# A change to a kernel

A Trainium2 kernel in raw Bass. Each change is traced through the code before it is run; then its result is given, and at the end why.

## The inputs

From the reference program:

~~~python
kernel_name = 'mk_audio_tower_d1_tok_audfeat256_r4_925321'
~~~

The reference program's inputs, by name, type and shape:

~~~text
x: float32 [128, 64, 750]
L0_tok_w: float32 [1, 64]
L0_tok_b: float32 [1]
L0_attn_w_qkv: float32 [192, 64]
L0_attn_b_qkv: float32 [192]
L0_attn_w_proj: float32 [64, 64]
L0_attn_b_proj: float32 [64]
L0_attn_scale: float32 []
L0_attn_riem_scale: float32 []
L0_attn_grassman_scale: float32 []
L0_attn_bn_gamma: float32 [24]
L0_attn_bn_beta: float32 [24]
L0_attn_bn_mean: float32 [24]
L0_attn_bn_var: float32 [24]
L0_attn_conv_w: float32 [8, 24]
L0_attn_conv_b: float32 [8]
L0_ffn_route_id: int32 [64]
L0_ffn_Wi: float32 [128, 64]
L0_ffn_bi: float32 [128]
L0_ffn_Wr: float32 [2, 16, 128, 128]
L0_ffn_br: float32 [2, 16, 128]
L0_ffn_Ws: float32 [2, 1, 128, 128]
L0_ffn_bs: float32 [2, 1, 128]
L0_ffn_Wo: float32 [64, 128]
L0_ffn_bo: float32 [64]
~~~

## The kernel

This version passes the check below. Parts that the changes do not touch are left out, as marked.

~~~python
from contextlib import ExitStack
import numpy as np
import concourse.bass as bass
import concourse.mybir as mybir
F32 = mybir.dt.float32
BF16 = mybir.dt.bfloat16
I32 = mybir.dt.int32
ALU = mybir.AluOpType
ACT = mybir.ActivationFunctionType
AX = mybir.AxisListType
B, C, T = 128, 64, 750
WIN = 8
N = (T + WIN - 1) // WIN
NP = 96
TP = N * WIN
H, D = 8, 8
PAIRS = B // 2
NT, NTAU = 6, 12
HID, EXP, LAYERS = 128, 16, 2
GP = 16
NG = PAIRS // GP
CP = 4
NCH = PAIRS // CP
HALF = TP // 2
LN_EPS = 1e-5
# ... lines 26 to 32 stand in the diff
        pool_step = ctx.enter_context(sem("pool_step"))
        dve_step = ctx.enter_context(sem("dve_step"))
        act_step = ctx.enter_context(sem("act_step"))
        pe_step = ctx.enter_context(sem("pe_step"))
        upper = ctx.enter_context(nc.sbuf_tensor("upper", [128, 1], F32))
        mask4 = ctx.enter_context(nc.sbuf_tensor("mask4", [128, 4], F32))
# ... lines 39 to 43 left out
        w_in = ctx.enter_context(nc.sbuf_tensor("w_in", [128, 6, 64], F32))
        wr_in = ctx.enter_context(nc.sbuf_tensor("wr_in", [128, 34, 128], F32))
        wi_in = ctx.enter_context(nc.sbuf_tensor("wi_in", [128, 64], F32))
# ... lines 47 to 51 left out
        ps_t = ctx.enter_context(nc.psum_tensor("ps_t", [128, 4, 512], F32))
# ... lines 53 to 56 left out
        def _(sp):
            def load(dst, src):
                sp.dma_start(dst, src).then_inc(param_in, 16)
# ... lines 60 to 96 left out
            sp.wait_ge(param_in, 16 * len(LOADS))
        n_loads = len(LOADS)
        @block.gpsimd
        def _(pool):
            done = 0
            def step(ins):
                nonlocal done
                done += 1
                ins.then_inc(pool_step, 1)
                pool.wait_ge(pool_step, done)
# ... lines 107 to 122 left out
                                    pattern=[[-8, 16]], channel_multiplier=1))
            step(pool.affine_select(out=m, in_=m, compare_op=ALU.is_ge, fill=0.0, base=7,
                                    pattern=[[8, 16]], channel_multiplier=-1))
            diagonal(k["delta_q"][:], 0, [[-8, 16], [-1, 8]], 1)
            for part in range(3):
                diagonal(k["pair_sel"][32 * part:32 * part + 32], 0, [[-2, GP], [-1, 2], [0, 64]], 1)
# ... lines 129 to 134 stand in the diff
        @block.vector
        def _(dve):
            done = 0
            def step(ins):
                nonlocal done
                done += 1
                ins.then_inc(dve_step, 1)
                dve.wait_ge(dve_step, done)
# ... lines 143 to 166 left out
            step(dve.tensor_scalar(k["score_w"][:], k["score_w"][:], tokw[:, 0:1], None, ALU.mult))
# ... lines 168 to 181 left out
                    step(dve.tensor_copy(k["w_bd"][q, s, q], ps_t[q, 0, s * 128 + 64 * b:s * 128 + 64 * b + 64]))
# ... lines 183 to 188 left out
                step(dve.tensor_copy(k["wi_bd"][q, b, :], ps_t[q, 1, 0:128]))
            step(dve.tensor_copy(k["wo_t"][:], ps_t[:, 1, 128:192]))
            step(dve.tensor_copy(k["ffn_bias"][:, 0:35], ps_t[:, 1, 192:227]))
            for l in range(LAYERS):
                dve.wait_ge(pe_step, 3)
                step(dve.tensor_tensor(shared_t[:, l, :], ps_t[:, 2, l * 128:l * 128 + 128], k["ident"][:], ALU.add))
# ... lines 195 to 215 left out
        def _(pe):
            pe.wait_ge(param_in, 16 * n_loads)
            pe.wait_ge(pool_step, marks["pool"])
            for s in range(4):
                mm = pe.transpose(ps_t[0:64, 0, s * 128:s * 128 + 128], w_in[:, s, :], k["ident"][:])
            mm = pe.transpose(ps_t[0:64, 1, 0:128], wi_in[:, :], k["ident"][:])
            for s in range(4):
                mm = pe.matmul(ps_t[64:128, 0, s * 128:s * 128 + 128], w_in[:, s, :], k["ident"][:], start=True, stop=True)
            mm.then_inc(pe_step, 1)
            pe.matmul(ps_t[64:128, 1, 0:128], wi_in[:, :], k["ident"][:], start=True, stop=True)
            pe.transpose(ps_t[:, 1, 128:192], wo_in[:, :], k["ident"][0:64, 0:64])
            pe.transpose(ps_t[:, 1, 192:227], bias_in[0:35, :], k["ident"][0:35, 0:35]).then_inc(pe_step, 1)
            for l in range(LAYERS):
                mm = pe.transpose(ps_t[:, 2, l * 128:l * 128 + 128], wr_in[:, 32 + l, :], k["ident"][:])
            mm.then_inc(pe_step, 1)
            for n in range(8):
                if n == 0:
                    pe.wait_ge(dve_step, marks["weights out"])
                if n >= 2:
                    pe.wait_ge(dve_step, marks["shared out"] + 4 * (n - 1))
# ... lines 236 to 246 stand in the diff
        scores_out = ctx.enter_context(sem("scores_out"))
        shifted = ctx.enter_context(sem("shifted"))
        exps = ctx.enter_context(sem("exps"))
        dve_step = ctx.enter_context(sem("dve_step"))
# ... lines 251 to 258 stand in the diff
        parts = ctx.enter_context(nc.sbuf_tensor("parts", [96, TP], BF16))
        prod = ctx.enter_context(nc.sbuf_tensor("prod", [128, 2, TP], F32))
# ... lines 261 to 300 stand in the diff
                act.activation(soft[:].rearrange("p w k -> p (w k)").rearrange("p (a t) -> p a t", a=2),
                               ps_score[:, :, 0:HALF], ACT.Identity, bias=k["tok_bias"][:, 0:1]).then_inc(scores_out, 1)
                act.wait_ge(shifted, g + 1)
# ... lines 304 to 358 stand in the diff
        pads = ctx.enter_context(sem("pads"))
        mean_done = ctx.enter_context(sem("mean_done"))
        centered = ctx.enter_context(sem("centered"))
        squared = ctx.enter_context(sem("squared"))
        var_done = ctx.enter_context(sem("var_done"))
        std_done = ctx.enter_context(sem("std_done"))
        rstd_done = ctx.enter_context(sem("rstd_done"))
        xn_done = ctx.enter_context(sem("xn_done"))
        qk_done = ctx.enter_context(sem("qk_done"))
        qk_out = ctx.enter_context(sem("qk_out"))
        tok_done = ctx.enter_context(sem("tok_done"))
        tok_out = ctx.enter_context(sem("tok_out"))
        gram_done = ctx.enter_context(sem("gram_done"))
        gram_out = ctx.enter_context(sem("gram_out"))
        stored = [ctx.enter_context(sem(f"stored{a}")) for a in range(2)]
        xc = ctx.enter_context(nc.sbuf_tensor("xc", [128, 2, CP, NP], F32))
        sq = ctx.enter_context(nc.sbuf_tensor("sq_ln", [128, 2, CP, NP], F32))
        rstd = ctx.enter_context(nc.sbuf_tensor("rstd", [128, 2, CP, NP], F32))
        xn = ctx.enter_context(nc.sbuf_tensor("xn", [128, 2, CP, NP], F32))
        tok = ctx.enter_context(nc.sbuf_tensor("tok", [96, 2, CP, 2, 192], F32))
        ps_mean = ctx.enter_context(nc.psum_tensor("ps_mean", [128, 512], F32))
        ps_var = ctx.enter_context(nc.psum_tensor("ps_var", [128, 512], F32))
        ps_qk = ctx.enter_context(nc.psum_tensor("ps_qk", [128, 2, 512], F32))
        ps_tok = ctx.enter_context(nc.psum_tensor("ps_tok", [96, 2, 512], F32))
        ps_gram = ctx.enter_context(nc.psum_tensor("ps_gram", [128, 512], F32))
        block = ctx.enter_context(nc.Block())
        W = CP * NP
        def flat(view):
            return view.rearrange("p r m -> p (r m)")
        @block.sync
        def _(sp):
            def store(c, a):
                sp.wait_ge(tok_out, CP * (c + 1))
                sp.dma_start(v_dram[bass.ds(c * 2 * CP, 2 * CP)].rearrange("b m f -> m b f"),
                             tok[:, a].rearrange("p r b f -> p (r b) f")[:, :, 128:192]).then_inc(stored[a], 16)
                sp.dma_start(top_dram[bass.ds(c * 2 * CP, 2 * CP)].rearrange("b m f -> m b f"),
                             tok[0:8, a].rearrange("p r b f -> p (r b) f")[:, :, 0:128]).then_inc(stored[a], 16)
            with sp.Fori(0, (NCH) // 2) as twice:
                c = twice * 2
                store(c, 0)
                store(c + 1, 1)
            for a in range(2):
# ... lines 401 to 473 stand in the diff
    with ExitStack() as ctx:
        top_in = ctx.enter_context(sem("top_in"))
        aug_zero = ctx.enter_context(sem("aug_zero"))
        turned = ctx.enter_context(sem("turned"))
        dve_step = ctx.enter_context(sem("dve_step"))
        roots = ctx.enter_context(sem("roots"))
        m_turned = ctx.enter_context(sem("m_turned"))
        aug = ctx.enter_context(nc.sbuf_tensor("aug", [128, KH, D, 2 * D], F32))
        top = ctx.enter_context(nc.sbuf_tensor("top", [128, D, KH, D], F32))
        rows = ctx.enter_context(nc.sbuf_tensor("head_rows", [128, KH, D, D], F32))
# ... lines 484 to 493 left out
        ps_turn = ctx.enter_context(nc.psum_tensor("ps_turn", [128, 8, 512], F32))
# ... lines 495 to 497 left out
        def _(sp):
            sp.dma_start(top[:].rearrange("p n k d -> p (n k d)"), top_dram.rearrange("b m f -> b (m f)")).then_inc(top_in, 16)
# ... lines 500 to 506 left out
        def _(act):
            act.wait_ge(dve_step, DIAG_STEP)
            act.activation(rs[:], diag[:], ACT.Sqrt).then_inc(roots, 1)
        @block.vector
        def _(dve):
            done = 0
            def step(ins):
                nonlocal done
                done += 1
                ins.then_inc(dve_step, 1)
                dve.wait_ge(dve_step, done)
# ... lines 518 to 594 left out
def attend(nc, q_cm, k_cm, m_t, o_cm, v_dram, k):
    sem = nc.semaphore
    N2 = 2 * N
    with ExitStack() as ctx:
# ... lines 599 to 611 left out
        sq = sb("sq", [128, 6, 2 * N2])
# ... lines 613 to 619 left out
        ps_dot = ctx.enter_context(nc.psum_tensor("ps_dot", [128, 2, 512], F32))
        ps_a = ctx.enter_context(nc.psum_tensor("ps_a", [128, 3, 512], F32))
        ps_x = ctx.enter_context(nc.psum_tensor("ps_x", [128, 512], F32))
        ps_b = ctx.enter_context(nc.psum_tensor("ps_b", [128, 512], F32))
        ps_o = ctx.enter_context(nc.psum_tensor("ps_o", [128, 512], F32))
# ... lines 625 to 713 left out
            def step(i, a, has_prev, has_next):
                prev = i - 1
                pe.wait_ge(s["q_ready"], i + 1)
                pe.wait_ge(s["keys_ready"], 3 * (i + 1))
                pe.wait_ge(s["turned_ready"], i + 1)
                for g in range(6):
                    j, mi = divmod(g, 2)
                    if has_prev or g >= 2:
                        pe.wait_ge(s["squared"], 6 * i + g - 1)
                    for t in (2 * j, 2 * j + 1):
                        mm = pe.matmul(ps_dot[:, g % 2, N2 * (t % 2):N2 * (t % 2) + N2],
                                       k_blk[:, a, mi * NT + t].rearrange("p k h m -> p (k h m)"), q_z[:, a, :], start=True, stop=True)
                    mm.then_inc(s["dots_done"], 1)
                    if has_prev and g == 0:
                        soft(prev, 1 - a, 0)
                    if has_prev and g == 2:
                        soft(prev, 1 - a, 1)
                    if has_next and g == 3:
                        turn_keys(i + 1, 1 - a)
                if has_prev:
                    pe.wait_ge(s["sub_done"], prev + 1)
                for j in range(3):
                    for t in (2 * j, 2 * j + 1):
                        mm = pe.matmul(ps_a[:, j, N2 * (t % 2):N2 * (t % 2) + N2], k_mix[:, a, t].rearrange("p q o m -> p (q o m)"),
                                       q_z[:, a, :], start=(t % 2 == 0), stop=False, skip_group_check=True)
                    if j == 2:
                        mm.then_inc(s["keys_used"], 1)
                    for mi in range(2):
                        pe.wait_ge(s["squared"], 6 * i + 2 * j + mi + 1)
                        mm = pe.matmul(ps_a[64 * mi:64 * mi + 64, j, 0:2 * N2], k["mix_w"][:], sq[:, 2 * j + mi, :],
                                       start=False, stop=True, skip_group_check=True)
                mm.then_inc(s["mixed"], 1)
                if has_prev:
                    soft(prev, 1 - a, 2)
# ... lines 748 to 766 left out
            def step(i, a, has_prev, has_next):
                for g in range(6):
                    if has_prev and g == 0:
                        act.wait_ge(s["mixed"], i)
                    act.wait_ge(s["dots_done"], 6 * i + g + 1)
                    act.activation(sq[:, g, :], ps_dot[:, g % 2, 0:2 * N2], ACT.Square).then_inc(s["squared"], 1)
                    if has_prev and g == 2:
                        shift_out(i - 1)
                    if has_next and g == 3:
                        turned_out(i + 1, 1 - a)
                if has_prev:
                    exps(i - 1)
# ... lines 779 to 783 left out
        def _(dve):
# ... lines 785 to 802 left out
            def output(i):
# ... lines 804 to 806 left out
                dve.tensor_tensor(o_cm[:, span(i, 1), 0:N].rearrange("p i n -> p (i n)"), ps_o[:, 0:N], inv[:], ALU.mult).then_inc(s["out_done"], 1)
            def shifted(prev, first=False):
                dve.wait_ge(s["max_out"], prev + 1)
                dve.wait_ge(s["av_done"], prev)
                dve.tensor_tensor(prob[:].rearrange("p (j t) n -> p j t n", t=2), ps_a[:, :, 0:2 * N2].rearrange("p j (t n) -> p j t n", t=2),
                                  shift[:].unsqueeze(1).unsqueeze(1).broadcast_to([128, 3, 2, N2]), ALU.subtract).then_inc(s["sub_done"], 1)
            def sums_of(prev):
                dve.wait_ge(s["exp_done"], prev + 1)
                dve.tensor_reduce(sums[:, 0, :], prob[:, 0:4, :].rearrange("p t n -> p n t"), AX.X, ALU.add)
                dve.tensor_tensor(sums[:, 1, :], prob[:, 4, :], prob[:, 5, :], ALU.add).then_inc(s["sum_done"], 1)
            def step(i, a, has_prev, has_next):
                if has_prev:
                    maxima(i - 1)
                if has_next:
                    queries(i + 1, 1 - a)
                if has_prev:
                    shifted(i - 1)
                    if has_prev == "two":
                        output(i - 2)
                    sums_of(i - 1)
# ... lines 827 to 842 left out
def feed_forward(nc, tokens, o_cm, out, k):
    sem = nc.semaphore
    with ExitStack() as ctx:
# ... lines 846 to 848 left out
        stored = [ctx.enter_context(sem(f"out_stored{a}")) for a in range(2)]
        def sb(name, shape):
            return ctx.enter_context(nc.sbuf_tensor(name, shape, F32))
        h1 = sb("h1", [128, 2, CP, N])
        xc = sb("f_xc", [128, 2, CP, N])
        sq = sb("f_sq", [128, 2, CP, N])
        rstd = sb("f_rstd", [128, 2, CP, N])
        xn = sb("f_xn", [128, 2, CP, N])
        hid = sb("hid", [128, 3, CP, 2, N])
        w_sel = sb("w_sel", [128, 2, CP, LAYERS, HID + 1])
        rows = sb("rows", [N, 2, CP, 2 * C])
        ps = ctx.enter_context(nc.psum_tensor("ps_f", [128, 8, 512], F32))
        block = ctx.enter_context(nc.Block())
        W = CP * N
        def flat(view):
            return view.rearrange("p r m -> p (r m)")
# ... lines 865 to 871 stand in the diff
                c = twice * 2
                store(c, 0)
                store(c + 1, 1)
            for a in range(2):
                sp.wait_ge(stored[a], 16 * NCH // 2)
        @block.gpsimd
        def _(pool):
            def select(c, a):
                if not (isinstance(c, int) and c < 2):
                    pool.wait_ge(s["lay_out"], 2 * CP * (c - 1))
                for r in range(CP):
                    e = pool.value_load(k["route"][0:1, span(c * CP + r, 1)], min_val=0, max_val=EXP)
                    pool.tensor_copy(w_sel[:, a, r].rearrange("p l f -> p (l f)"),
                                     k["ffn_w"][:, bass.ds(e, 1)].rearrange("p e l f -> p (e l f)")).then_inc(s["sel_done"], 1)
            select(0, 0)
            select(1, 1)
            with pool.Fori(1, (NCH) // 2) as twice:
                c = twice * 2
                select(c, 0)
# ... lines 891 to 976 stand in the diff
            return ctx.enter_context(nc.sbuf_tensor(name, shape, dt))
        k = {
            "ident": sb("ident", [128, 128]), "ident_g": sb("ident_g", [128, 4, 128]),
            "score_w": sb("score_w", [128, GP, 32]), "pair_sel": sb("pair_sel", [96, GP, 128], BF16),
            "mean_w": sb("mean_w", [128, 128]), "w_bd": sb("w_bd", [128, 4, 128]), "w_tok": sb("w_tok", [128, 2, 192]),
            "wi_bd": sb("wi_bd", [128, 2, HID]), "wo_t": sb("wo_t", [128, C]), "mask16": sb("mask16", [128, 16]),
            "delta_q": sb("delta_q", [128, 16, 8]), "delta": sb("delta", [128, 8]), "hmask": sb("hmask", [128, 8]),
            "conv1": sb("conv1", [128, 8]), "mix_w": sb("mix_w", [128, 64]), "conv_const": sb("conv_const", [128, 1]),
            "vmask": sb("vmask", [128, NT, H]), "den_w": sb("den_w", [128, 2, 64]), "tok_bias": sb("tok_bias", [32, 1]),
            "qkv_bias": sb("qkv_bias", [128, 3]), "proj_bias": sb("proj_bias", [128, 1]), "ln_eps": sb("ln_eps", [128, 1]),
            "bias_row": sb("bias_row", [96, 2, 192]), "bo_row": sb("bo_row", [N, 2, C]),
            "ffn_w": sb("ffn_w", [128, EXP + 1, LAYERS, HID + 1]), "ffn_bias": sb("ffn_bias", [128, 35]),
            "route_in": sb("route_in", [1, PAIRS], I32), "route": sb("route", [1, PAIRS], I32),
        }
# ... lines 991 to 998 stand in the diff
                project(nc, tokens, q_cm, k_cm, gram, v_dram, top_dram, k)
                orthogonalise(nc, gram, m_t, top_dram, k)
            attend(nc, q_cm, k_cm, m_t, q_cm, v_dram, k)
            feed_forward(nc, tokens, q_cm, out, k)
_PARAMS = {
    "tok_w": "L0_tok_w", "tok_b": "L0_tok_b", "w_qkv": "L0_attn_w_qkv", "b_qkv": "L0_attn_b_qkv", "w_proj": "L0_attn_w_proj",
# ... lines 1005 to 1029 left out
~~~

## The check

Each version is built for the chip and then run in the instruction-level simulator with its race detector on. The run must end, and the outputs must be finite and agree with the reference within bounds. A version can fail by a data race, a semaphore race, a deadlock, NaN or inf, wrong values, a read of memory that it has not written, or a refusal by the build. The simulator fills memory that was never written with NaN and refuses most reads of bytes that still belong to an earlier tile.

## Change 1, to the kernel above

~~~diff
--- before.py
+++ after.py
@@ -26,7 +26,7 @@
 BN_EPS = 1e-5
 def raw(ap, offset, pattern):
     return bass.AP(ap.tensor, offset, pattern)
-def constants(nc, sb, p, k):
+def constants(nc, p, x_g, x_in, k):
     sem = nc.semaphore
     with ExitStack() as ctx:
         param_in = ctx.enter_context(sem("param_in"))
@@ -129,6 +129,8 @@
             marks["pool"] = done
         @block.scalar
         def _(act):
+            for g in range(2):
+                load_group(act, p["x"], x_g, x_in, g, g)
             act.wait_ge(dve_step, 2)
             act.activation(bn_rows[:, 3, :], bn_rows[:, 3, :], ACT.Sqrt).then_inc(act_step, 1)
             act.activation(bn_col[:, :, 1], bn_col[:, :, 1], ACT.Sqrt).then_inc(act_step, 1)
@@ -236,11 +238,16 @@
                 for q in range(4):
                     mm = pe.transpose(ps_t[:, 3 if n % 2 else 0, q * 128:q * 128 + 128], wr_in[:, 4 * n + q, :], k["ident"][:])
                 mm.then_inc(pe_step, 1)
-def pool_windows(nc, x, tokens, k):
+GROUP_LOADS = GP // 4
+def load_group(eng, x, x_g, x_in, g, a):
+    rows = x.rearrange("b f t -> (b f) t").rearrange("(n p) t -> p n t", p=128)
+    for q in range(GROUP_LOADS):
+        at = g * GP + 4 * q
+        eng.dma_start(x_g[:, a, 4 * q:4 * q + 4, 0:T],
+                      rows[:, slice(at, at + 4) if isinstance(g, int) else bass.ds(at, 4), :]).then_inc(x_in[a], 16)
+def pool_windows(nc, x, x_g, x_in, tokens, k):
     sem = nc.semaphore
-    rows = x.rearrange("b f t -> (b f) t").rearrange("(n p) t -> p n t", p=128)
     with ExitStack() as ctx:
-        x_in = [ctx.enter_context(sem(f"x_in{a}")) for a in range(2)]
         x_used = ctx.enter_context(sem("x_used"))
         pad_zero = ctx.enter_context(sem("pad_zero"))
         scores_done = ctx.enter_context(sem("scores_done"))
@@ -251,8 +258,6 @@
         weights_done = ctx.enter_context(sem("weights_done"))
         spread_done = ctx.enter_context(sem("spread_done"))
         spread_used = ctx.enter_context(sem("spread_used"))
-        prod_done = ctx.enter_context(sem("prod_done"))
-        x_g = ctx.enter_context(nc.sbuf_tensor("x_g", [128, 2, GP, TP], F32))
         soft = ctx.enter_context(nc.sbuf_tensor("soft", [32, N, WIN], F32))
         rest = ctx.enter_context(nc.sbuf_tensor("rest", [32, TP], F32))
         stat = ctx.enter_context(nc.sbuf_tensor("stat", [32, 2, N], F32))
@@ -261,40 +266,48 @@
         ps_score = ctx.enter_context(nc.psum_tensor("ps_score", [32, 2, 512], F32))
         ps_spread = ctx.enter_context(nc.psum_tensor("ps_spread", [128, 4, 512], F32))
         block = ctx.enter_context(nc.Block())
-        LOADS_G = GP // 4
         @block.sync
         def _(sp):
-            with sp.Fori(0, (NG) // 2) as twice:
-                g = twice * 2
+            with sp.Fori(1, NG // 2) as n:
                 for a in range(2):
-                    sp.wait_ge(x_used, (g + a + 1) * 1)
-                    for q in range(LOADS_G):
-                        sp.dma_start(x_g[:, a, 4 * q:4 * q + 4, 0:T],
-                                     rows[:, bass.ds((g + a) * GP + 4 * q, 4), :]).then_inc(x_in[a], 16)
+                    sp.wait_ge(x_used, 2 * n + a - 1)
+                    load_group(sp, x, x_g, x_in, 2 * n + a, a)
+        def groups(eng, group):
+            with eng.Fori(0, NG // 2 - 1) as n:
+                group(2 * n, 0, n, True)
+                group(2 * n + 1, 1, n, True)
+            group(NG - 2, 0, NG // 2 - 1, True)
+            group(NG - 1, 1, NG // 2 - 1, False)
         @block.tensor
         def _(pe):
-            with pe.Fori(0, (NG) // 2) as twice:
-                g = twice * 2
-                for a in range(2):
-                    pe.wait_ge(x_in[a], (twice + 1) * 16 * LOADS_G)
-                    pe.wait_ge(pad_zero, 1)
-                    pe.wait_ge(scores_out, g + a + 1)
+            def score(a, n):
+                for half in range(2):
+                    mm = pe.matmul(ps_score[:, half, 0:HALF], k["score_w"][:, n, :], x_g[:, a, n, half * HALF:half * HALF + HALF],
+                                   start=(n == 0), stop=(n == GP - 1))
+                return mm
+            def group(g, a, twin, has_next):
+                if has_next:
+                    pe.wait_ge(x_in[1 - a], (twin + (1 if a else 0) + 1) * 16 * GROUP_LOADS)
+                    pe.wait_ge(scores_out, g + 1)
+                pe.wait_ge(weights_done, g + 1)
+                for n in range(GP):
+                    pe.wait_ge(spread_used, g * GP + n + 1)
                     for half in range(2):
-                        for n in range(GP):
-                            mm = pe.matmul(ps_score[:, half, 0:HALF], k["score_w"][:, n, :],
-                                           x_g[:, a, n, half * HALF:half * HALF + HALF],
-                                           start=(n == 0), stop=(n == GP - 1))
+                        mm = pe.matmul(ps_spread[:, 2 * (n % 2) + half, 0:HALF], k["pair_sel"][:, n, :],
+                                       parts[:, half * HALF:half * HALF + HALF], start=True, stop=True)
+                    mm.then_inc(spread_done, 1)
+                    if has_next:
+                        mm = score(1 - a, n)
+                if has_next:
                     mm.then_inc(scores_done, 1)
-                    pe.wait_ge(weights_done, g + a + 1)
-                    for n in range(GP):
-                        pe.wait_ge(spread_used, (g + a) * GP + n + 1)
-                        for half in range(2):
-                            mm = pe.matmul(ps_spread[:, 2 * (n % 2) + half, 0:HALF], k["pair_sel"][:, n, :],
-                                           parts[:, half * HALF:half * HALF + HALF], start=True, stop=True)
-                        mm.then_inc(spread_done, 1)
+            pe.wait_ge(x_in[0], 16 * GROUP_LOADS)
+            pe.wait_ge(pad_zero, 1)
+            for n in range(GP):
+                mm = score(0, n)
+            mm.then_inc(scores_done, 1)
+            groups(pe, group)
         @block.scalar
         def _(act):
-            act.sem_inc(scores_out, 1)
             with act.Fori(0, NG) as g:
                 act.wait_ge(scores_done, g + 1)
                 act.wait_ge(weights_done, g)
@@ -304,55 +317,61 @@
                 act.activation(soft[:], soft[:], ACT.Exp).then_inc(exps, 1)
         @block.vector
         def _(dve):
+            def softmax(i):
+                def step(n, ins):
+                    ins.then_inc(dve_step, 1)
+                    dve.wait_ge(dve_step, i * 8 + n)
+                def over(view):
+                    return view.unsqueeze(2).broadcast_to([32, N, WIN])
+                dve.wait_ge(scores_out, i + 1)
+                step(1, dve.tensor_reduce(stat[:, 0, :], soft[:], AX.X, ALU.max))
+                dve.tensor_tensor(soft[:], soft[:], over(stat[:, 0, :]), ALU.subtract).then_inc(shifted, 1)
+                dve.wait_ge(exps, i + 1)
+                step(2, dve.tensor_reduce(stat[:, 0, :], soft[:], AX.X, ALU.add))
+                step(3, dve.reciprocal(stat[:, 1, :], stat[:, 0, :]))
+                step(4, dve.tensor_tensor(soft[:], soft[:], over(stat[:, 1, :]), ALU.mult))
+                flat = soft[:].rearrange("p w k -> p (w k)")
+                dve.wait_ge(spread_done, i * GP)
+                step(5, dve.tensor_copy(parts[0:32, :], flat))
+                step(6, dve.tensor_tensor(rest[:], flat, parts[0:32, :], ALU.subtract))
+                step(7, dve.tensor_copy(parts[32:64, :], rest[:]))
+                step(8, dve.tensor_tensor(flat, rest[:], parts[32:64, :], ALU.subtract))
+                dve.tensor_copy(parts[64:96, :], flat).then_inc(weights_done, 1)
+            def group(g, a, twin, has_next):
+                for n in range(GP):
+                    dve.wait_ge(spread_done, g * GP + n + 1)
+                    dve.tensor_tensor(prod[:, n % 2, :].rearrange("p (a t) -> p a t", a=2),
+                                      x_g[:, a, n, :].rearrange("p (a t) -> p a t", a=2),
+                                      ps_spread[:, 2 * (n % 2):2 * (n % 2) + 2, 0:HALF], ALU.mult).then_inc(spread_used, 1)
+                    dve.wait_ge(spread_used, g * GP + n + 3)
+                    at = slice(g * GP + n, g * GP + n + 1) if isinstance(g, int) else bass.ds(g * GP + n, 1)
+                    dve.tensor_reduce(tokens[:, at, 0:N], prod[:, n % 2, :].rearrange("p (w k) -> p w k", k=WIN), AX.X, ALU.add)
+                dve.sem_inc(x_used, 1)
+                if has_next:
+                    softmax(g + 1)
             dve.memset(x_g[:, :, :, T:TP], 0.0).then_inc(pad_zero, 1)
-            dve.sem_inc(x_used, 2)
             dve.sem_inc(spread_used, 2)
-            with dve.Fori(0, (NG) // 2) as twice:
-                g = twice * 2
-                for a in range(2):
-                    i = g + a
-                    def step(n, ins):
-                        ins.then_inc(dve_step, 1)
-                        dve.wait_ge(dve_step, i * 8 + n)
-                    def over(view):
-                        return view.unsqueeze(2).broadcast_to([32, N, WIN])
-                    dve.wait_ge(scores_out, i + 2)
-                    step(1, dve.tensor_reduce(stat[:, 0, :], soft[:], AX.X, ALU.max))
-                    dve.tensor_tensor(soft[:], soft[:], over(stat[:, 0, :]), ALU.subtract).then_inc(shifted, 1)
-                    dve.wait_ge(exps, i + 1)
-                    step(2, dve.tensor_reduce(stat[:, 0, :], soft[:], AX.X, ALU.add))
-                    step(3, dve.reciprocal(stat[:, 1, :], stat[:, 0, :]))
-                    dve.wait_ge(spread_done, i * GP)
-                    step(4, dve.tensor_tensor(soft[:], soft[:], over(stat[:, 1, :]), ALU.mult))
-                    flat = soft[:].rearrange("p w k -> p (w k)")
-                    step(5, dve.tensor_copy(parts[0:32, :], flat))
-                    step(6, dve.tensor_tensor(rest[:], flat, parts[0:32, :], ALU.subtract))
-                    step(7, dve.tensor_copy(parts[32:64, :], rest[:]))
-                    step(8, dve.tensor_tensor(flat, rest[:], parts[32:64, :], ALU.subtract))
-                    dve.tensor_copy(parts[64:96, :], flat).then_inc(weights_done, 1)
-                    for n in range(GP):
-                        dve.wait_ge(spread_done, i * GP + n + 1)
-                        ins = dve.tensor_tensor(prod[:, n % 2, :].rearrange("p (a t) -> p a t", a=2),
-                                                x_g[:, a, n, :].rearrange("p (a t) -> p a t", a=2),
-                                                ps_spread[:, 2 * (n % 2):2 * (n % 2) + 2, 0:HALF], ALU.mult)
-                        ins.then_inc(spread_used, 1)
-                        dve.wait_ge(spread_used, i * GP + n + 3)
-                        ins = dve.tensor_reduce(tokens[:, bass.ds(i * GP + n, 1), 0:N],
-                                                prod[:, n % 2, :].rearrange("p (w k) -> p w k", k=WIN), AX.X, ALU.add)
-                        ins.then_inc(prod_done, 1)
-                    ins = dve.sem_inc(x_used, 1)
+            softmax(0)
+            groups(dve, group)
 def span(c, n):
     return slice(c * n, c * n + n) if isinstance(c, int) else bass.ds(c * n, n)
-def two_stages(eng, count, first, second):
-    first(0, 0, 0)
+def two_stages(eng, count, first, second, order):
+    def both(c, a, n):
+        for stage, part in order:
+            if stage:
+                second(part, c, a, n)
+            else:
+                first(part, c + 1, 1 - a, n + a)
+    def alone(stage, which, c, a, n):
+        for s, part in order:
+            if s == which:
+                stage(part, c, a, n)
+    alone(first, 0, 0, 0, 0)
     with eng.Fori(0, count // 2 - 1) as n:
-        first(2 * n + 1, 1, n)
-        second(2 * n, 0, n)
-        first(2 * n + 2, 0, n + 1)
-        second(2 * n + 1, 1, n)
-    first(count - 1, 1, count // 2 - 1)
-    second(count - 2, 0, count // 2 - 1)
-    second(count - 1, 1, count // 2 - 1)
+        both(2 * n, 0, n)
+        both(2 * n + 1, 1, n)
+    both(count - 2, 0, count // 2 - 1)
+    alone(second, 1, count - 1, 1, count // 2 - 1)
 def project(nc, tokens, q_cm, k_cm, gram, v_dram, top_dram, k):
     sem = nc.semaphore
     with ExitStack() as ctx:
@@ -401,73 +420,82 @@
                 sp.wait_ge(stored[a], 32 * NCH // 2)
         @block.tensor
         def _(pe):
-            def norm(c, a, n):
-                pe.wait_ge(pads, c + 1)
-                pe.wait_ge(centered, c)
-                pe.matmul(ps_mean[:, 0:W], k["mean_w"][:], tokens[:, span(c, CP), :], start=True, stop=True).then_inc(mean_done, 1)
-                pe.wait_ge(squared, c + 1)
-                pe.wait_ge(std_done, c)
-                pe.matmul(ps_var[:, 0:W], k["mean_w"][:], flat(sq[:, a]), start=True, stop=True).then_inc(var_done, 1)
-            def products(c, a, n):
-                pe.wait_ge(xn_done, c + 1)
-                pe.wait_ge(qk_out, 2 * c)
-                for s in range(2):
-                    pe.matmul(ps_qk[:, s, 0:W], k["w_bd"][:, s, :], flat(xn[:, a]), start=True, stop=True).then_inc(qk_done, 1)
-                for r in range(CP):
+            def norm(part, c, a, n):
+                if part == 0:
+                    pe.wait_ge(pads, c + 1)
+                    pe.wait_ge(centered, c)
+                    pe.matmul(ps_mean[:, 0:W], k["mean_w"][:], tokens[:, span(c, CP), :], start=True, stop=True).then_inc(mean_done, 1)
+                if part == 1:
+                    pe.wait_ge(squared, c + 1)
+                    pe.wait_ge(std_done, c)
+                    pe.matmul(ps_var[:, 0:W], k["mean_w"][:], flat(sq[:, a]), start=True, stop=True).then_inc(var_done, 1)
+            def products(part, c, a, n):
+                if part == 0:
+                    pe.wait_ge(xn_done, c + 1)
+                    pe.wait_ge(qk_out, 2 * c)
+                    for s in range(2):
+                        pe.matmul(ps_qk[:, s, 0:W], k["w_bd"][:, s, :], flat(xn[:, a]), start=True, stop=True).then_inc(qk_done, 1)
+                for r in ((0, 1), (2, 3))[part]:
                     pe.wait_ge(tok_out, CP * c + max(r - 1, 0))
                     pe.matmul(ps_tok[:, r % 2, 0:384], xn[:, a, r, :], k["w_tok"][:].rearrange("p b f -> p (b f)"),
                               start=True, stop=True).then_inc(tok_done, 1)
-                pe.wait_ge(gram_out, c)
-                pe.wait_ge(tok_out, CP * (c + 1))
-                for r in range(CP):
-                    for b in range(2):
-                        for j in range(4):
-                            rows = tok[0:N, a, r, b, 32 * j:32 * j + 32]
-                            mm = pe.matmul(ps_gram[32 * j:32 * j + 32, 64 * r + 32 * b:64 * r + 32 * b + 32], rows, rows,
-                                           start=True, stop=True)
-                mm.then_inc(gram_done, 1)
-            two_stages(pe, NCH, norm, products)
+                if part == 1:
+                    pe.wait_ge(gram_out, c)
+                    pe.wait_ge(tok_out, CP * (c + 1))
+                    for r in range(CP):
+                        for b in range(2):
+                            for j in range(4):
+                                rows = tok[0:N, a, r, b, 32 * j:32 * j + 32]
+                                mm = pe.matmul(ps_gram[32 * j:32 * j + 32, 64 * r + 32 * b:64 * r + 32 * b + 32], rows, rows,
+                                               start=True, stop=True)
+                    mm.then_inc(gram_done, 1)
+            two_stages(pe, NCH, norm, products, [(0, 0), (1, 0), (0, 1), (1, 1)])
         @block.scalar
         def _(act):
-            def norm(c, a, n):
-                act.wait_ge(centered, c + 1)
-                act.wait_ge(var_done, c)
-                act.activation(sq[:, a], xc[:, a], ACT.Square).then_inc(squared, 1)
-                act.wait_ge(var_done, c + 1)
-                act.wait_ge(xn_done, c)
-                act.activation(flat(rstd[:, a]), ps_var[:, 0:W], ACT.Sqrt, bias=k["ln_eps"][:, 0:1]).then_inc(std_done, 1)
-            def products(c, a, n):
-                at = span(c, CP)
-                for s, out in enumerate((q_cm, k_cm)):
-                    act.wait_ge(qk_done, 2 * c + s + 1)
-                    act.activation(out[:, at, :], ps_qk[:, s, 0:W].rearrange("p (r m) -> p r m", r=CP), ACT.Identity,
-                                   bias=k["qkv_bias"][:, s:s + 1]).then_inc(qk_out, 1)
-                at = span(c, 2 * CP)
-                act.wait_ge(gram_done, c + 1)
-                act.activation(gram[:, at, :], ps_gram[:, 0:256].rearrange("p (b e) -> p b e", e=32), ACT.Copy).then_inc(gram_out, 1)
-            two_stages(act, NCH, norm, products)
+            def norm(part, c, a, n):
+                if part == 0:
+                    act.wait_ge(centered, c + 1)
+                    act.wait_ge(var_done, c)
+                    act.activation(sq[:, a], xc[:, a], ACT.Square).then_inc(squared, 1)
+                if part == 1:
+                    act.wait_ge(var_done, c + 1)
+                    act.wait_ge(xn_done, c)
+                    act.activation(flat(rstd[:, a]), ps_var[:, 0:W], ACT.Sqrt, bias=k["ln_eps"][:, 0:1]).then_inc(std_done, 1)
+            def products(part, c, a, n):
+                if part == 0:
+                    for s, out in enumerate((q_cm, k_cm)):
+                        act.wait_ge(qk_done, 2 * c + s + 1)
+                        act.activation(out[:, span(c, CP), :], ps_qk[:, s, 0:W].rearrange("p (r m) -> p r m", r=CP), ACT.Identity,
+                                       bias=k["qkv_bias"][:, s:s + 1]).then_inc(qk_out, 1)
+                if part == 1:
+                    act.wait_ge(gram_done, c + 1)
+                    act.activation(gram[:, span(c, 2 * CP), :], ps_gram[:, 0:256].rearrange("p (b e) -> p b e", e=32), ACT.Copy).then_inc(gram_out, 1)
+            two_stages(act, NCH, norm, products, [(0, 0), (1, 0), (0, 1), (1, 1)])
         @block.vector
         def _(dve):
-            def norm(c, a, n):
+            def norm(part, c, a, n):
                 at = span(c, CP)
-                dve.tensor_copy(tokens[:, at, N:NP], tokens[:, at, N - 2:N]).then_inc(pads, 1)
-                dve.wait_ge(mean_done, c + 1)
-                dve.tensor_tensor(xc[:, a], tokens[:, at, :], ps_mean[:, 0:W].rearrange("p (r m) -> p r m", r=CP),
-                                  ALU.subtract).then_inc(centered, 1)
-                dve.wait_ge(std_done, c + 1)
-                dve.reciprocal(rstd[:, a], rstd[:, a]).then_inc(rstd_done, 1)
-                dve.wait_ge(rstd_done, c + 1)
-                if not (isinstance(c, int) and c == 0):
-                    dve.wait_ge(tok_done, CP * (c - 1))
-                dve.tensor_tensor(xn[:, a], xc[:, a], rstd[:, a], ALU.mult).then_inc(xn_done, 1)
-            def products(c, a, n):
-                dve.wait_ge(stored[a], 32 * n)
-                dve.wait_ge(gram_done, c)
-                for r in range(CP):
+                if part == 0:
+                    dve.tensor_copy(tokens[:, at, N:NP], tokens[:, at, N - 2:N]).then_inc(pads, 1)
+                    dve.wait_ge(mean_done, c + 1)
+                    dve.tensor_tensor(xc[:, a], tokens[:, at, :], ps_mean[:, 0:W].rearrange("p (r m) -> p r m", r=CP),
+                                      ALU.subtract).then_inc(centered, 1)
+                if part == 1:
+                    dve.wait_ge(std_done, c + 1)
+                    dve.reciprocal(rstd[:, a], rstd[:, a]).then_inc(rstd_done, 1)
+                    dve.wait_ge(rstd_done, c + 1)
+                    if not (isinstance(c, int) and c == 0):
+                        dve.wait_ge(tok_done, CP * (c - 1))
+                    dve.tensor_tensor(xn[:, a], xc[:, a], rstd[:, a], ALU.mult).then_inc(xn_done, 1)
+            def products(part, c, a, n):
+                if part == 0:
+                    dve.wait_ge(stored[a], 32 * n)
+                    dve.wait_ge(gram_done, c)
+                for r in ((0, 1), (2, 3))[part]:
                     dve.wait_ge(tok_done, CP * c + r + 1)
                     dve.tensor_tensor(tok[:, a, r].rearrange("p b f -> p (b f)"), ps_tok[:, r % 2, 0:384],
                                       k["bias_row"][:].rearrange("p b f -> p (b f)"), ALU.add).then_inc(tok_out, 1)
-            two_stages(dve, NCH, norm, products)
+            two_stages(dve, NCH, norm, products, [(0, 0), (1, 0), (0, 1), (1, 1)])
 def orthogonalise(nc, gram, m_t, top_dram, k):
     sem = nc.semaphore
     KH = 2 * H
@@ -865,7 +893,7 @@
         @block.sync
         def _(sp):
             def store(c, a):
-                sp.wait_ge(s["row_out"], CP * (c + 1))
+                sp.wait_ge(s["row_out"], c + 1)
                 sp.dma_start(out[span(c, 2 * CP)].rearrange("b n f -> n b f"),
                              rows[:, a].rearrange("n r (b f) -> n (r b) f", b=2)).then_inc(stored[a], 16)
             with sp.Fori(0, (NCH) // 2) as twice:
@@ -891,86 +919,101 @@
                 select(c + 1, 1)
         @block.tensor
         def _(pe):
-            def norm(c, a, n):
-                pe.wait_ge(s["h1_done"], c)
-                pe.matmul(ps[:, 0, 0:W], k["w_bd"][:, 3, :], o_cm[:, span(c, CP), 0:N], start=True, stop=True).then_inc(s["proj_done"], 1)
-                pe.wait_ge(s["h1_done"], c + 1)
-                pe.wait_ge(s["centered"], c)
-                pe.matmul(ps[:, 1, 0:W], k["mean_w"][:], flat(h1[:, a]), start=True, stop=True).then_inc(s["mean_done"], 1)
-                pe.wait_ge(s["squared"], c + 1)
-                pe.wait_ge(s["std_done"], c)
-                pe.matmul(ps[:, 2, 0:W], k["mean_w"][:], flat(sq[:, a]), start=True, stop=True).then_inc(s["var_done"], 1)
-            def layers(c, a, n):
-                pe.wait_ge(s["xn_done"], c + 1)
-                for b in range(2):
-                    pe.wait_ge(s["hid_out"], 2 * c + b)
-                    pe.matmul(ps[:, 3, 0:W], k["wi_bd"][:, b, :], flat(xn[:, a]), start=True, stop=True).then_inc(s["hid_done"], 1)
-                pe.wait_ge(s["hid_out"], 2 * c + 2)
-                for l in range(LAYERS):
+            def norm(part, c, a, n):
+                if part == 0:
+                    pe.wait_ge(s["h1_done"], c)
+                    pe.matmul(ps[:, 0, 0:W], k["w_bd"][:, 3, :], o_cm[:, span(c, CP), 0:N], start=True, stop=True).then_inc(s["proj_done"], 1)
+                if part == 1:
+                    pe.wait_ge(s["h1_done"], c + 1)
+                    pe.wait_ge(s["centered"], c)
+                    pe.matmul(ps[:, 1, 0:W], k["mean_w"][:], flat(h1[:, a]), start=True, stop=True).then_inc(s["mean_done"], 1)
+                if part == 2:
+                    pe.wait_ge(s["squared"], c + 1)
+                    pe.wait_ge(s["std_done"], c)
+                    pe.matmul(ps[:, 2, 0:W], k["mean_w"][:], flat(sq[:, a]), start=True, stop=True).then_inc(s["var_done"], 1)
+            def layer(l, c, a):
+                for r in range(CP):
+                    u = l * CP + r
+                    if l == 0:
+                        pe.wait_ge(s["sel_done"], CP * c + r + 1)
+                    else:
+                        pe.wait_ge(s["lay_out"], 2 * CP * c + r + 1)
+                    pe.wait_ge(s["lay_out"], 2 * CP * c + max(u - 1, 0))
+                    pe.matmul(ps[:, 4 + u % 2, 0:2 * N], w_sel[:, a, r, l, 0:HID], hid[:, l, r].rearrange("p b n -> p (b n)"),
+                              start=True, stop=True).then_inc(s["lay_done"], 1)
+            def layers(part, c, a, n):
+                if part == 0:
+                    pe.wait_ge(s["xn_done"], c + 1)
+                    pe.wait_ge(s["hid_out"], 2 * c)
+                    for b in range(2):
+                        pe.matmul(ps[:, (3, 7)[b], 0:W], k["wi_bd"][:, b, :], flat(xn[:, a]), start=True, stop=True).then_inc(s["hid_done"], 1)
+                if part == 1:
+                    pe.wait_ge(s["hid_out"], 2 * c + 2)
+                    layer(0, c, a)
+                if part == 2:
+                    layer(1, c, a)
+                    pe.wait_ge(s["row_out"], c)
                     for r in range(CP):
-                        u = l * CP + r
-                        pe.wait_ge(s["sel_done"], CP * c + r + 1)
-                        pe.wait_ge(s["lay_out"], 2 * CP * c + (u - 1 if u else 0))
-                        if l:
-                            pe.wait_ge(s["lay_out"], 2 * CP * c + r + 1)
-                        pe.matmul(ps[:, 4 + u % 2, 0:2 * N], w_sel[:, a, r, l, 0:HID], hid[:, l, r].rearrange("p b n -> p (b n)"),
-                                  start=True, stop=True).then_inc(s["lay_done"], 1)
-                for r in range(CP):
-                    pe.wait_ge(s["lay_out"], 2 * CP * c + CP + r + 1)
-                    pe.wait_ge(s["row_out"], CP * c + max(r - 1, 0))
-                    o = ps[0:N, 6 + r % 2, 0:2 * C]
-                    pe.matmul(o, h1[:, a, r, :], k["ident"][:], start=True, stop=False, skip_group_check=True)
-                    for b in range(2):
-                        mm = pe.matmul(o[:, C * b:C * b + C], hid[:, 2, r, b, :], k["wo_t"][:], start=False, stop=True, skip_group_check=True)
+                        pe.wait_ge(s["lay_out"], 2 * CP * c + CP + r + 1)
+                        o = ps[0:N, 6, 2 * C * r:2 * C * r + 2 * C]
+                        pe.matmul(o, h1[:, a, r, :], k["ident"][:], start=True, stop=False, skip_group_check=True)
+                        for b in range(2):
+                            mm = pe.matmul(o[:, C * b:C * b + C], hid[:, 2, r, b, :], k["wo_t"][:], start=False, stop=True, skip_group_check=True)
                     mm.then_inc(s["out_done"], 1)
-            two_stages(pe, NCH, norm, layers)
+            two_stages(pe, NCH, norm, layers, [(0, 0), (1, 0), (0, 1), (1, 1), (0, 2), (1, 2)])
         @block.scalar
         def _(act):
-            def norm(c, a, n):
-                act.wait_ge(s["centered"], c + 1)
-                act.wait_ge(s["var_done"], c)
-                act.activation(sq[:, a], xc[:, a], ACT.Square).then_inc(s["squared"], 1)
-                act.wait_ge(s["var_done"], c + 1)
-                act.wait_ge(s["xn_done"], c)
-                act.activation(flat(rstd[:, a]), ps[:, 2, 0:W], ACT.Sqrt, bias=k["ln_eps"][:, 0:1]).then_inc(s["std_done"], 1)
-            def layers(c, a, n):
-                for b in range(2):
-                    act.wait_ge(s["hid_done"], 2 * c + b + 1)
+            def norm(part, c, a, n):
+                if part == 1:
+                    act.wait_ge(s["centered"], c + 1)
+                    act.wait_ge(s["var_done"], c)
+                    act.activation(sq[:, a], xc[:, a], ACT.Square).then_inc(s["squared"], 1)
+                if part == 2:
+                    act.wait_ge(s["var_done"], c + 1)
+                    act.wait_ge(s["xn_done"], c)
+                    act.activation(flat(rstd[:, a]), ps[:, 2, 0:W], ACT.Sqrt, bias=k["ln_eps"][:, 0:1]).then_inc(s["std_done"], 1)
+            def layers(part, c, a, n):
+                if part == 0:
                     act.wait_ge(s["lay_done"], 2 * CP * c)
-                    act.activation(hid[:, 0, :, b, :], ps[:, 3, 0:W].rearrange("p (r n) -> p r n", r=CP), ACT.Relu,
-                                   bias=k["ffn_bias"][:, 34:35]).then_inc(s["hid_out"], 1)
-                for l in range(LAYERS):
-                    for r in range(CP):
-                        u = l * CP + r
-                        act.wait_ge(s["lay_done"], 2 * CP * c + u + 1)
-                        act.wait_ge(s["out_done"], CP * c)
-                        act.activation(hid[:, l + 1, r].rearrange("p b n -> p (b n)"), ps[:, 4 + u % 2, 0:2 * N], ACT.Relu,
-                                       bias=w_sel[:, a, r, l, HID:HID + 1]).then_inc(s["lay_out"], 1)
-            two_stages(act, NCH, norm, layers)
+                    for b in range(2):
+                        act.wait_ge(s["hid_done"], 2 * c + b + 1)
+                        act.activation(hid[:, 0, :, b, :], ps[:, (3, 7)[b], 0:W].rearrange("p (r n) -> p r n", r=CP), ACT.Relu,
+                                       bias=k["ffn_bias"][:, 34:35]).then_inc(s["hid_out"], 1)
+                    return
+                l = part - 1
+                act.wait_ge(s["out_done"], c)
+                for r in range(CP):
+                    u = l * CP + r
+                    act.wait_ge(s["lay_done"], 2 * CP * c + u + 1)
+                    act.activation(hid[:, l + 1, r].rearrange("p b n -> p (b n)"), ps[:, 4 + u % 2, 0:2 * N], ACT.Relu,
+                                   bias=w_sel[:, a, r, l, HID:HID + 1]).then_inc(s["lay_out"], 1)
+            two_stages(act, NCH, norm, layers, [(1, 0), (0, 1), (1, 1), (0, 2), (1, 2)])
         @block.vector
         def _(dve):
-            def norm(c, a, n):
-                dve.wait_ge(s["proj_done"], c + 1)
-                if not (isinstance(c, int) and c < 2):
-                    dve.wait_ge(s["out_done"], CP * (c - 1))
-                dve.scalar_tensor_tensor(out=h1[:, a], in0=ps[:, 0, 0:W].rearrange("p (r n) -> p r n", r=CP), scalar=k["proj_bias"][:, 0:1],
-                                         in1=tokens[:, span(c, CP), 0:N], op0=ALU.add, op1=ALU.add).then_inc(s["h1_done"], 1)
-                dve.wait_ge(s["mean_done"], c + 1)
-                dve.wait_ge(s["h1_done"], c + 1)
-                dve.tensor_tensor(flat(xc[:, a]), flat(h1[:, a]), ps[:, 1, 0:W], ALU.subtract).then_inc(s["centered"], 1)
-                dve.wait_ge(s["std_done"], c + 1)
-                dve.reciprocal(rstd[:, a], rstd[:, a]).then_inc(s["rstd_done"], 1)
-                dve.wait_ge(s["rstd_done"], c + 1)
-                if not (isinstance(c, int) and c < 2):
-                    dve.wait_ge(s["hid_done"], 2 * (c - 1))
-                dve.tensor_tensor(xn[:, a], xc[:, a], rstd[:, a], ALU.mult).then_inc(s["xn_done"], 1)
-            def layers(c, a, n):
+            def norm(part, c, a, n):
+                if part == 0:
+                    dve.wait_ge(s["proj_done"], c + 1)
+                    if not (isinstance(c, int) and c < 2):
+                        dve.wait_ge(s["out_done"], c - 1)
+                    dve.scalar_tensor_tensor(out=h1[:, a], in0=ps[:, 0, 0:W].rearrange("p (r n) -> p r n", r=CP), scalar=k["proj_bias"][:, 0:1],
+                                             in1=tokens[:, span(c, CP), 0:N], op0=ALU.add, op1=ALU.add).then_inc(s["h1_done"], 1)
+                    dve.wait_ge(s["mean_done"], c + 1)
+                    dve.wait_ge(s["h1_done"], c + 1)
+                    dve.tensor_tensor(flat(xc[:, a]), flat(h1[:, a]), ps[:, 1, 0:W], ALU.subtract).then_inc(s["centered"], 1)
+                if part == 1:
+                    dve.wait_ge(s["std_done"], c + 1)
+                    dve.reciprocal(rstd[:, a], rstd[:, a]).then_inc(s["rstd_done"], 1)
+                    dve.wait_ge(s["rstd_done"], c + 1)
+                    if not (isinstance(c, int) and c < 2):
+                        dve.wait_ge(s["hid_done"], 2 * (c - 1))
+                    dve.tensor_tensor(xn[:, a], xc[:, a], rstd[:, a], ALU.mult).then_inc(s["xn_done"], 1)
+            def layers(part, c, a, n):
                 dve.wait_ge(stored[a], 16 * n)
-                for r in range(CP):
-                    dve.wait_ge(s["out_done"], CP * c + r + 1)
-                    dve.tensor_tensor(rows[:, a, r, :], ps[0:N, 6 + r % 2, 0:2 * C], k["bo_row"][:].rearrange("p b f -> p (b f)"),
-                                      ALU.add).then_inc(s["row_out"], 1)
-            two_stages(dve, NCH, norm, layers)
+                dve.wait_ge(s["out_done"], c + 1)
+                dve.tensor_tensor(rows[:, a], ps[0:N, 6, :].rearrange("p (r f) -> p r f", r=CP),
+                                  k["bo_row"][:].rearrange("p b f -> p (b f)").unsqueeze(1).broadcast_to([N, CP, 2 * C]),
+                                  ALU.add).then_inc(s["row_out"], 1)
+            two_stages(dve, NCH, norm, layers, [(0, 0), (0, 1), (1, 0)])
 def audio_layer(nc, p, out, debug=None):
     with ExitStack() as ctx:
         def sb(name, shape, dt=F32):
@@ -991,8 +1034,11 @@
         tokens = sb("tokens", [128, PAIRS, NP])
         v_dram = nc.dram_tensor("v_rows", (B, NP, C), F32).ap()
         top_dram = nc.dram_tensor("top_rows", (B, D, 2 * C), F32).ap()
-        constants(nc, sb, p, k)
-        pool_windows(nc, p["x"], tokens, k)
+        with ExitStack() as first:
+            x_g = first.enter_context(nc.sbuf_tensor("x_g", [128, 2, GP, TP], F32))
+            x_in = [first.enter_context(nc.semaphore(f"x_in{a}")) for a in range(2)]
+            constants(nc, p, x_g, x_in, k)
+            pool_windows(nc, p["x"], x_g, x_in, tokens, k)
         with nc.sbuf_tensor("q_cm", [128, PAIRS, NP], F32) as q_cm, nc.sbuf_tensor("k_cm", [128, PAIRS, NP], F32) as k_cm, \
                 nc.sbuf_tensor("m_t", [128, PAIRS, D], F32) as m_t:
             with nc.sbuf_tensor("gram", [128, B, 32], F32) as gram:
~~~

### Trace

1. The diff, in order.
- `constants`: drops `sb`, gains `x_g, x_in`; ACT issues `load_group` for groups 0 and 1.
- `pool_windows`: `x_g` and `x_in` come from outside. SP loads only groups 2 and 3. PE interleaves the next group's scores with this group's spreads. Initial increments of `scores_out` and `x_used`, and `prod_done`, go away. The softmax is hoisted.
- `two_stages`: stages are split into parts, ordered per engine.
- `project`: norm and products each in two parts.
- `feed_forward`: PE in three parts; hidden in banks 3 and 7; all four rows in bank 6; `out_done` and `row_out` once per chunk.
- `audio_layer`: `x_g` and `x_in` live across `constants` and `pool_windows`.

2. Space. `x_g` takes 2·16·752·4 = 96256 bytes, `tokens` 24576, `k` about 36000, and the printed staging (`w_in` 1536, `wr_in` 17408, `wi_in` 256) 19200. That is about 176000 of roughly 212992 usable bytes (the Trainium skill's SBUF page gives about 208 KiB). The hidden staging tensors have about 37000 bytes left. In `pool_windows` the other tensors add about 14 KB. Room is sufficient on printed lines. Whether hidden lines of `constants` use `sb` cannot be seen; the printed allocations use `ctx.enter_context`.

3. Early loads. Each group is four DMAs of 16, so `x_in[0]` and `x_in[1]` each reach 64. They write columns 0:T; `dve.memset(x_g[:, :, :, T:TP], 0.0)` writes other columns. Can the block exit lose them? `x_in` and `x_g` outlive `constants`, and PE waits `x_in[0]` at 64 before `score(0, n)`. The staging freed at the exit is not touched by these DMAs.

4. Reload. NG = 4, so SP's loop runs only n = 1: wait `x_used` ≥ 1, load group 2 into slot 0; wait ≥ 2, load group 3 into slot 1. DVE's `sem_inc(x_used, 1)` is not attached to a compute instruction: can it fire during a read of `x_g`? The wait `spread_used >= g*GP+n+3` counts the initial 2 plus the current multiply, so at n = 15 every multiply of the group has finished. PE's score reads of group g precede the spreads of g, and DVE waited for those. The slot is free.

5. PE's `x_in` waits. group(0): `x_in[1]` ≥ 64. group(1): `x_in[0]` ≥ (0+1+1)·64 = 128. group(2): `x_in[1]` ≥ (1+0+1)·64 = 128. group(3) has no next. Each value is the full total at that time, and the second batch is issued only after the first was waited for, so no partial completion of another batch can meet it.

6. `scores_out` without its initial increment. PE in group g overwrites `ps_score` after `scores_out >= g+1`, meaning group g was copied. `softmax(i)` waits i+1. ACT's copy into `soft` waits `weights_done >= g`, so the previous softmax's last read is over. `softmax(g+1)` writes `parts` only after `spread_done >= (g+1)*GP`; moving the multiply of `soft` above that wait touches no `parts` bytes. Calls are softmax 0, 1, 2, 3, eight steps each, matching `i*8+n`.

7. Deadlock in pooling? DVE group 0 needs only spreads; then x_used = 1 and softmax(1) needs scores 1, produced by PE in group 0. PE group 1 waits for group 2's load, already released by x_used = 1. PE group 2 waits for x_used = 2, which DVE reaches from group 1's spreads. The chain moves.
Each half's score accumulation has its own bank, and the spreads use four others, so a start in one does not clear bits of another. `prod_done` had no printed waiter. Rewriting `prod[n%2]` happens after the n+1 multiply was waited for, and that follows reduce n in DVE's strict FIFO.

8. `two_stages`. c = 2n: first gets (2n+1, slot 1, n); c = 2n+1: first gets (2n+2, slot 0, n+1). Count 16: loop c = 0..13, then both(14, 0, 7) giving first(15, 1, 7), then second(15, 1, 7). Nothing is skipped or doubled. In the loop c+1 is a register value even for chunk 1, where `c - 1` gives 0, a harmless wait.

9. `project`, both(c). PE: mean c+1; qk and tok 0, 1 of c; var c+1; tok 2, 3 and gram of c. ACT: square c+1; qk copies; sqrt c+1; gram copy. DVE: center c+1; tok adds 0, 1; xn c+1; tok adds 2, 3. Does DVE's xn hold up PE? It needs `std_done`, thus var, which PE issues before tok 2; tok 2 and 3 need only `tok_out` 4c+1 and 4c+2, met by part 0. The gram waits 4c+4, which follows xn.
Buffers: `xn[1-a]` waits `tok_done` 4c, all of chunk c-1, and qk precedes tok on PE, whose matmuls complete in order. `tok[a]` waits `gram_done` c and `stored` 32n before r = 0. `ps_tok` at r = 2 waits until r = 0 was read. All ordered.

10. `feed_forward` progress. PE: proj(c+1), hid(c), mean(c+1), layer 0(c), var(c+1), layer 1 and rows(c). ACT: hid Relu, square, layer 0, sqrt, layer 1. DVE: h1 and xc, then xn, then rows. DVE's h1 for c+1 waits `out_done` c, reached in the previous trip. PE's mean comes after hid(c), whose `xn_done` c+1 is from the previous trip. ACT's square follows the hid Relus, which need hid and `lay_done` 8c, from earlier chunks. var needs `squared` c+2; the layer 1 matmuls then need ACT layer 0, already issued, and at r = 2 and 3 also ACT layer 1 of row r - 2, which follows sqrt and so var, issued before them. No cycle at c = 0, 7 or 14; at 15 only second runs, everything needed being present.

11. `feed_forward` hazards. Banks 3 and 7: `hid_out` 2c before both, and bank 7 is no longer a row bank. `hid[:,0]` is rewritten after `lay_done` 8c; `hid[:,2]` after `out_done` c. w_sel: Pool waits `lay_out` 8(c-1), every layer of chunk c-2. Banks 4 and 5: u waits for `lay_out` 8c+u-1, so u-2 was read. `xn` waits `hid_done` 2(c'-1), enough with a slot of two.

12. Bank 6 holds 4·128 = 512 fp32, exactly one bank. Does the start at r = 1 destroy r = 0? The Trainium skill's PSUM page says a start clears written bits over the bank but not data. Group r = 0 has already had both additions, since `for b` finishes before the next r, so no later matmul adds there. PE waits `row_out` c before the first, and DVE waits `out_done` c+1, incremented after the r loop by the last matmul. PE and DVE never share the bank at once.

13. The wide DVE add: output [94, 4, 128], PSUM input 512 split into 4 by 128, `bo_row` [94, 128] broadcast to the same. One PSUM input and one SBUF input, legal. The store waits `row_out` c+1, matching one increment per chunk; eight stores per slot give 128 = 16·NCH//2.

14. Forecast. No fault follows from the printed lines. The riskiest new access is the shared bank 6, closed by `pe.wait_ge(s["row_out"], c)`, by DVE's wait for `out_done` c+1 and by sequential groups; next are the ACT loads left in flight across a block, closed by PE's `x_in` waits. The residue is hidden lines of `constants`. The version is expected to pass.

Verdict before the run: it passes the check (chance of passing: 88 in 100).

### Result

The version passed the check.

## Why change 1 passed

A near version failed with a data race:

~~~text
PsumBankConflict: PSUM bank conflict (core 0): DVE READ(ps_f) and the earlier PE WRITE(ps_f) both use PSUM bank 6, partitions 0-31, and nothing orders them: the earlier instruction is PE instruction #4018 and engine DVE is only synchronized with PE instructions through #4009.
Prior Instruction I-3462 :  PE Matmult out=[dt.float32@ps_f_set+3520:[[4096, 94], [1, 64]]] in=[dt.float32@wo_t_set:[[64, 128], [1, 64]], dt.float32@hid_set+2162:[[2256, 128], [1, 94]]] start_tensor_calc=False stop_tensor_calc=True tile_size=(128, 128) tile_position=(0, 0)  update:S[f_out_done]++1
[cut]
~~~

From that version to this one (the hunks that bear on the fault; 3 others are left out):

~~~diff
--- before.py
+++ after.py
@@ -953,12 +953,12 @@
                 if part == 2:
                     layer(1, c, a)
+                    pe.wait_ge(s["row_out"], c)
                     for r in range(CP):
                         pe.wait_ge(s["lay_out"], 2 * CP * c + CP + r + 1)
-                        pe.wait_ge(s["row_out"], CP * c)
                         o = ps[0:N, 6, 2 * C * r:2 * C * r + 2 * C]
                         pe.matmul(o, h1[:, a, r, :], k["ident"][:], start=True, stop=False, skip_group_check=True)
                         for b in range(2):
                             mm = pe.matmul(o[:, C * b:C * b + C], hid[:, 2, r, b, :], k["wo_t"][:], start=False, stop=True, skip_group_check=True)
-                        mm.then_inc(s["out_done"], 1)
+                    mm.then_inc(s["out_done"], 1)
             two_stages(pe, NCH, norm, layers, [(0, 0), (1, 0), (0, 1), (1, 1), (0, 2), (1, 2)])
         @block.scalar
@@ -1010,8 +1010,8 @@
             def layers(part, c, a, n):
                 dve.wait_ge(stored[a], 16 * n)
-                for r in range(CP):
-                    dve.wait_ge(s["out_done"], CP * c + r + 1)
-                    dve.tensor_tensor(rows[:, a, r, :], ps[0:N, 6, 2 * C * r:2 * C * r + 2 * C], k["bo_row"][:].rearrange("p b f -> p (b f)"),
-                                      ALU.add).then_inc(s["row_out"], 1)
+                dve.wait_ge(s["out_done"], c + 1)
+                dve.tensor_tensor(rows[:, a], ps[0:N, 6, :].rearrange("p (r f) -> p r f", r=CP),
+                                  k["bo_row"][:].rearrange("p b f -> p (b f)").unsqueeze(1).broadcast_to([N, CP, 2 * C]),
+                                  ALU.add).then_inc(s["row_out"], 1)
             two_stages(dve, NCH, norm, layers, [(0, 0), (0, 1), (1, 0)])
 def audio_layer(nc, p, out, debug=None):
~~~

The easiest place to break is bank 6 of `ps_f`. It now holds all four rows of a chunk, 4 × 128 = 512 fp32. PE fills it with twelve matmuls and DVE empties it.

In the near version `mm.then_inc(s["out_done"], 1)` stood inside the row loop and DVE waited `CP * c + r + 1`. DVE could therefore read row 0 while PE wrote later rows. The columns were disjoint but the bank was the same.

The message shows this. The PE write at offset 3520 lies 448 past the start of bank 6 (3072), which is r = 3, b = 1. DVE was synchronised only through PE #4009, nine instructions before #4018. At three matmuls a row that is likely the end of row 0, so the read is likely that of row 0.

Here the increment follows the loop, on the last matmul, and DVE waits `out_done` at `c + 1` before one add over the bank. In the other direction, `pe.wait_ge(s["row_out"], c)` keeps PE off the bank until chunk c-1 has been read.

The rule is in the message and in the Trainium skill's PSUM page: two engines must be ordered by bank and 32-partition quadrant, not by address. Completion in issue order on PE makes the single increment cover all twelve matmuls.

On a chip. No chip run of this version is shown, and a pass in the simulator leaves that open.

The trace in hindsight. The forecast was right. Step 12 decided it: it asked about bank 6, counted 512 fp32, and closed both directions with `row_out` at c and `out_done` at c + 1. The near run confirms that this was the live risk.

Step 7 has one false wording: "PE group 2 waits for x_used = 2". PE waits `x_in[1]` at (1+0+1)·64 = 128; it is SP that waits `x_used` at 2 before loading group 3. The chain still moves.

The other counts hold on recount. Step 2 rested partly on left-out lines of `constants`, and step 7 on `prod_done` having no printed waiter. The pass settles the build, the space and the absence of a deadlock in the simulator.

To carry over. When several row outputs are packed into one PSUM bank, check that the reading engine waits for the last matmul into that bank, not for its own columns, and that the next chunk's first matmul waits for the read.
